# A change to a kernel

A Trainium2 kernel in raw Bass. Each change is traced through the code before it is run; then its result is given, and at the end why.

## The inputs

From the reference program:

~~~python
kernel_name = 'mk_gnn_resnorm_d4_gnn_r16_0a25a1'
~~~

The reference program's inputs, by name, type and shape:

~~~text
x: float32 [3125, 256]
src: int32 [53125]
dst: int32 [53125]
edge_type_3: int32 [53125]
edge_type_8: int32 [53125]
edge_weight: float32 [53125]
node_type_4: int32 [3125]
L0_gnn_W: float32 [256, 256]
L0_gnn_M: float32 [256, 256]
L1_gnn_W0: float32 [256, 256]
L1_gnn_al0: float32 [4, 64]
L1_gnn_ar0: float32 [4, 64]
L1_gnn_b0: float32 [256]
L1_gnn_W1: float32 [256, 256]
L1_gnn_al1: float32 [4, 64]
L1_gnn_ar1: float32 [4, 64]
L1_gnn_b1: float32 [256]
L2_gnn_W_Q: float32 [3, 4, 8, 32, 32]
L2_gnn_W_K: float32 [3, 4, 8, 32, 32]
L2_gnn_W_V: float32 [3, 4, 8, 32, 32]
L2_gnn_W_E: float32 [3, 3, 8, 32, 32]
L2_gnn_mu: float32 [3, 8, 3]
L2_gnn_Wo: float32 [3, 256, 256]
L2_gnn_bo: float32 [3, 256]
L2_gnn_ln1_g: float32 [3, 256]
L2_gnn_ln1_b: float32 [3, 256]
L2_gnn_ln2_g: float32 [3, 256]
L2_gnn_ln2_b: float32 [3, 256]
L2_gnn_w1: float32 [3, 256, 1024]
L2_gnn_b1: float32 [3, 1024]
L2_gnn_w2: float32 [3, 1024, 256]
L2_gnn_b2: float32 [3, 256]
L2_gnn_out_g: float32 [256]
L2_gnn_out_b: float32 [256]
L3_gnn_weight: float32 [8, 8192]
~~~

## The kernel

This version passes the check below. Parts that the changes do not touch are left out, as marked.

~~~python
from collections import namedtuple
from contextlib import ExitStack, contextmanager
import numpy as np
import concourse.bass as bass
from concourse import mybir
F32 = mybir.dt.float32
BF16 = mybir.dt.bfloat16
I32 = mybir.dt.int32
ALU = mybir.AluOpType
ACT = mybir.ActivationFunctionType
AX = mybir.AxisListType
P = 128
# ... lines 13 to 25 left out
PAIRS = (E + 255 * T) // 256
PAIRS += -PAIRS % 8
CH = 2 * PAIRS
BODY = 8
CHS = (E + (P - 1) * T) // P
# ... lines 31 to 33 left out
NW = CH // WC
NWS = -(-CHS // WC)
# ... lines 36 to 47 left out
Lay = namedtuple("Lay", "nw pair tile lo lo_row pen link")
# ... lines 49 to 57 left out
    def wait(self, at=None):
# ... lines 59 to 74 left out
def build(nc, io):
    out = io["out"]
    rec = nc.dram_tensor("rec", ((CHS + 2) * P, REC), F32, kind="Internal").ap()
    tab_y = nc.dram_tensor("tab_y", ((T + 1) * P, D), F32, kind="Internal").ap()
    tab_z = nc.dram_tensor("tab_z", (NP, W8), F32, kind="Internal").ap()
    tab_kv = nc.dram_tensor("tab_kv", (3 * NP, D + W8), F32, kind="Internal").ap()
    keep_x = nc.dram_tensor("keep_x", (P, T * D), F32, kind="Internal").ap()
    keep_h = nc.dram_tensor("keep_h", (P, T * D), F32, kind="Internal").ap()
    keep_i8 = nc.dram_tensor("keep_i8", (P, CHS), I32, kind="Internal").ap()
    keep_w = nc.dram_tensor("keep_w", (P, CHS), F32, kind="Internal").ap()
    keep_lo = nc.dram_tensor("keep_lo", (P, CHS), F32, kind="Internal").ap()
    keep_ts = nc.dram_tensor("keep_ts", (1, CHS), I32, kind="Internal").ap()
    lo_row_s = nc.dram_tensor("lo_row_s", (1, CHS * P), BF16, kind="Internal").ap()
    keep_lp = nc.dram_tensor("keep_lp", (P, CH), F32, kind="Internal").ap()
    keep_tp = nc.dram_tensor("keep_tp", (1, PAIRS), I32, kind="Internal").ap()
    keep_pen = nc.dram_tensor("keep_pen", (P, NW * (P + 1)), BF16, kind="Internal").ap()
    keep_link = nc.dram_tensor("keep_link", (P, NW * 2 * LH), BF16, kind="Internal").ap()
    lo_row_p = nc.dram_tensor("lo_row_p", (1, CH * P), BF16, kind="Internal").ap()
    tab_h = nc.dram_tensor("tab_h", (8 * NP, D), F32, kind="Internal").ap()
# ... lines 94 to 153 left out
    with ExitStack() as sorting:
# ... lines 155 to 278 left out
        with stage() as s:
# ... lines 280 to 324 left out
            py = s.ps("py", [P, 512])
# ... lines 326 to 334 left out
            with nc.Block() as blk:
# ... lines 336 to 471 left out
                def _(e):
                    L = Link(e, s_v)
                    nc.vector.memset(ty_i[:, :], 0).then_inc(s_tz, 1)
                    B = Link(e, s_vp)
                    nc.vector.tensor_reduce(tot[:, :], pref[:, :, 1:EJ + 1], AX.X, ALU.add).then_inc(s_tp, 1)
                    B.do(nc.vector.memset(zero[:, :], 0.0))
                    B.do(nc.vector.memset(send[:, 0:1], 0.0))
                    e.wait_ge(s_mp, 1)
                    B.step(nc.vector.tensor_scalar(chunks_i[:, :], pty[:, T:2 * T], float(P - 1), None, ALU.add))
                    B.step(nc.vector.tensor_scalar(chunks_i[:, :], chunks_i[:, :], 7, None, ALU.logical_shift_right))
                    B.step(nc.vector.tensor_copy(chunks[:, :], chunks_i[:, :]))
                    B.step(nc.vector.tensor_tensor_scan(send[:, 1:T + 1], zero[:, :], chunks[:, :], 0.0, ALU.add, ALU.add))
                    B.step(nc.vector.scalar_tensor_tensor(base[:, :], send[:, 0:T], float(P), pty[:, 0:T], ALU.mult, ALU.add))
                    for t in range(T):
                        B.do(nc.vector.tensor_tensor_scan(pref[:, t, 1:EJ], pref[:, t, 1:EJ], pref[:, t, 1:EJ],
                                                          base[:, t:t + 1], ALU.add, ALU.max))
                    B.do(nc.vector.tensor_copy(pref[:, :, 0], base[:, :]))
                    B.wait()
                    e.sem_inc(s_pr, 1)
                    e.wait_ge(s_tri, 4)
                    for u in range(NSORT):
# ... lines 493 to 495 left out
                        if u == 0:
                            e.wait_ge(s_up, 4)
                            B.do(nc.vector.tensor_tensor(own[:, 0, :], send[0:T, 1:T + 1], ident[0:T, 0:T], ALU.mult))
                            B.do(nc.vector.tensor_copy(qp_f[:, :], q_i[:, 0:PAIRS]))
                            B.step(nc.vector.tensor_copy(q_f[:, :], q_i[:, :]))
                            B.step(nc.vector.tensor_reduce(ends[:, 0:1], own[:, 0, :], AX.X, ALU.add))
                            nc.vector.tensor_scalar(q_f[:, :], q_f[:, :], ends[:, 0:1], None, ALU.is_ge).then_inc(s_qt, 1)
                        if u == 2:
                            e.wait_ge(s_qm, 1)
                            nc.vector.tensor_scalar(tiles_s[:, :], pty[0:1, 0:CHS], float(T - 1), None, ALU.min).then_inc(s_ts, 1)
                            B.step(nc.vector.tensor_scalar(pairs_i[:, :], chunks[:, :], 1.0, None, ALU.add))
                            B.step(nc.vector.tensor_scalar(pairs_i[:, :], pairs_i[:, :], 1, None, ALU.logical_shift_right))
                            B.step(nc.vector.tensor_copy(pairs[:, :], pairs_i[:, :]))
                            B.do(nc.vector.scalar_tensor_tensor(odd[:, :], pairs[:, :], 2.0, chunks[:, :], ALU.mult, ALU.subtract))
                            B.step(nc.vector.tensor_tensor_scan(pend[:, :], zero[:, :], pairs[:, :], 0.0, ALU.add, ALU.add))
                            B.step(nc.vector.tensor_tensor(own[:, 1, :], pend[0:T, :], ident[0:T, 0:T], ALU.mult))
                            B.step(nc.vector.tensor_reduce(ends[:, 1:2], own[:, 1, :], AX.X, ALU.add))
                            nc.vector.tensor_scalar(qp_f[:, :], qp_f[:, :], ends[:, 1:2], None, ALU.is_ge).then_inc(s_qp, 1)
                        if u == 4:
                            e.wait_ge(s_qn, 1)
                            nc.vector.tensor_scalar(tiles_p[:, :], ptp[0:1, 0:PAIRS], float(T - 1), None, ALU.min).then_inc(s_ts, 1)
                            for g in range(LG):
                                B.do(nc.vector.tensor_scalar(at[:, 0, g:g + 1], part_c[:, :], float(g * P), None, ALU.add))
                            B.wait()
                            B.do(nc.vector.tensor_scalar(at[:, 1, :], at[:, 0, :], 0.5, None, ALU.mult))
                            B.step(nc.vector.tensor_scalar(at[:, 2, :], at[:, 0, :], 1.0, 0.5, ALU.add, ALU.mult))
                        if u == 5:
                            for g in range(LG):
                                B.do(nc.vector.scalar_tensor_tensor(below[:, g, :], pend[:, :], at[:, 1, g:g + 1], odd[:, :],
                                                                    ALU.is_le, ALU.mult, accum_out=less[:, 0, g:g + 1]))
                                B.do(nc.vector.scalar_tensor_tensor(below[:, LG + g, :], pend[:, :], at[:, 2, g:g + 1], odd[:, :],
                                                                    ALU.is_equal, ALU.mult, accum_out=less[:, 1, g:g + 1]))
                            B.wait()
                            B.step(nc.vector.scalar_tensor_tensor(less[:, 1, :], less[:, 1, :], float(CH), less[:, 0, :],
                                                                  ALU.mult, ALU.subtract))
                            B.step(nc.vector.tensor_tensor(less[:, 1, :], less[:, 1, :], at[:, 0, :], ALU.add))
                            B.step(nc.vector.tensor_scalar(map_i[:, :], less[:, 1, :], float(CHS), None, ALU.min))
                        if u == 1:
                            e.wait_ge(s_ti, 32)
                            nc.vector.tensor_copy(ty_r[:, :], ty_i[:, :]).then_inc(s_tr, 1)
                        if u == 3:
                            e.wait_ge(s_tt, 1)
                            for t in range(NT):
                                L.do(nc.vector.tensor_scalar(masks[:, :, t], pty[:, 0:T], float(t), None, ALU.is_equal))
                        if last:
                            L.step(nc.vector.memset(drow[:, u % 2, SORT_J - 1, LASTCOL:EP], -1))
                        e.wait_ge(s_d[u % 2], u // 2 * 16 + 16)
                        for k in range(SORT_J):
                            L.do(nc.vector.scalar_tensor_tensor(eq[:, k, :], drow[:, u % 2, k, :], dcol[:, k:k + 1], tri[:, :],
                                                                ALU.is_equal, ALU.mult, accum_out=same[:, k:k + 1]))
                        e.wait_ge(s_l, u + 1)
                        L.step(nc.vector.tensor_tensor(sel[:, :, :], pl[:, 0:SORT_J * T].rearrange("p (j t) -> p j t", t=T),
                                                       oh_hi[:, j0:j0 + SORT_J, :], ALU.mult))
                        L.step(nc.vector.tensor_reduce(spos[:, :], sel[:, :, :], AX.X, ALU.add))
                        e.sem_inc(s_f, 1)
                        if last:
                            L.step(nc.vector.tensor_tensor(spos[:, SORT_J - 1:SORT_J], spos[:, SORT_J - 1:SORT_J], beyond[:, :],
                                                           ALU.add))
                        nc.vector.tensor_tensor(slot[:, j0:j0 + SORT_J], spos[:, :], same[:, :], ALU.add).then_inc(s_r, 1)
                    e.wait_ge(s_r, NSORT)
                @blk.gpsimd
                def _(e):
                    nc.gpsimd.memset(upper[:, :], 1.0).then_inc(s_up, 1)
                    nc.gpsimd.memset(ones[:, :], 1.0).then_inc(s_up, 1)
                    nc.gpsimd.iota(q_i[:, :], pattern=[[1, CHS]], base=0, channel_multiplier=0).then_inc(s_up, 1)
                    e.wait_ge(s_up, 3)
                    nc.gpsimd.affine_select(out=upper[:, :], in_=upper[:, :], compare_op=ALU.is_gt, fill=0.0,
                                            base=0, pattern=[[1, P]], channel_multiplier=-1).then_inc(s_up, 1)
                    nc.gpsimd.memset(tri[:, :], 1.0).then_inc(s_tri, 1)
                    e.wait_ge(s_tri, 1)
                    nc.gpsimd.affine_select(out=tri[:, :], in_=tri[:, :], compare_op=ALU.is_gt, fill=0.0, base=0,
                                            pattern=[[-1, EP]], channel_multiplier=1).then_inc(s_tri, 1)
                    nc.gpsimd.memset(beyond[:, :], 0.0).then_inc(s_tri, 1)
                    e.wait_ge(s_tri, 3)
                    nc.gpsimd.affine_select(out=beyond[:, :], in_=beyond[:, :], compare_op=ALU.is_gt, fill=float((CHS + 1) * P),
                                            base=LASTCOL, pattern=[[0, 1]], channel_multiplier=-1).then_inc(s_tri, 1)
                    for u in range(NSORT):
                        e.wait_ge(s_r, u + 1)
                        e.sem_inc(s_go, 1)
                        for j in range(u * SORT_J, (u + 1) * SORT_J):
                            nc.gpsimd.indirect_dma_start(
                                out=rec, out_offset=bass.IndirectOffsetOnAxis(ap=slot[:, j:j + 1], axis=0),
                                in_=R[:, j, :], in_offset=None).then_inc(s_out, 16)
                    e.wait_ge(s_out, 16 * EJ)
    acc = keep("acc", [P, T, W8])
    mine = keep("mine", [P, HD // 2, 2])
    one_r = keep("one_r", [1, P])
    neg_r = keep("neg_r", [1, HD])
    one_c = keep("one_c", [P, 1])
    neg_i = keep("neg_i", [P, P])
    def tables(es, pair):
        nw, n, steps_ = (NW, CH, PAIRS) if pair else (NWS, CHS, CHS)
        own = lambda name, shape, dt=F32: es.enter_context(nc.sbuf_tensor(nc.make_name(name, True), shape, dt))
        return Lay(nw, pair, own("tile_", [1, steps_], I32), own("lo_", [P, n]), lo_row_p if pair else lo_row_s,
                   own("pen", [P, nw, P + 1], BF16), own("link", [P, nw, 2 * LH], BF16))
    def tiles_at(engine, table, i, n):
        _, vals = nc.values_load_multi_w_load_instructions(
            table[0:1, bass.ds(i, n)], engines=[engine], min_val=0, max_val=T - 1,
            skip_runtime_bounds_check_because="they come from a minimum with T - 1")
        return vals
    def order(text):
        return [(x[0], int(x[1:] or 0)) for x in text.split()]
    ORDER_V_DOTS = order("s0 W0 P6 s1 R0 W1 P7 s2 t D1 s3 A0 R1 W2 D2 s4 A1 W3 D3 A2 s5 R2 A3 s6 A4 s7 R3 A5")
# ... lines 599 to 604 stand in the diff
        order_v = ORDER_V_DOTS if dots else ORDER_V_SUMS
        order_t = ORDER_T_DOTS if dots else ORDER_T_SUMS
        RW, LOB = 4, 3
        NQ, UC = WC // 4, 2 if lay.pair else 1
        NU, NB = WC // UC, 3 if dots else 5
        QU, HU = NU // NQ, NU // 2
        NEAR = WC - 4
        NP, NS = (2 * NQ, NU) if dots else (2, NQ)
        US = NU // NS
        quads = lambda w: NQ if lay.pair or w < nw - 1 else NQ // 2
        count = lambda w: QU * quads(w)
        units = lambda p: range(p * NU // 8, (p + 1) * NU // 8)
        with stage() as s:
            if dots:
                ring = s.sb("ring", [P, NEAR, (RW + 1) * W8])
                far = H[:, :, :].rearrange("p t d -> p (t d)")[:, 0:(WC - NEAR) * (RW + 1) * W8].rearrange("p (c x) -> p c x", c=WC - NEAR)
                def span(w, c0, c1, a, b):
                    o = w % RW * W8
                    if c1 <= NEAR:
                        return ring[:, c0:c1, o + a:o + b]
                    return far[:, c0 - NEAR:c1 - NEAR, o + a:o + b]
            else:
                ring = s.sb("ring", [P, RW, WC, row])
                def span(w, c0, c1, a, b):
                    return ring[:, w % RW, c0:c1, a:b]
            def one(w, c, a, b):
                return span(w, c, c + 1, a, b).rearrange("p c x -> p (c x)")
            oh = scratch[:, 0:2 * WC * P].rearrange("p (b c n) -> p b c n", b=2, c=WC)
            if dots:
                prod = scratch[:, 2 * WC * P:2 * WC * P + 2 * 4 * D].rearrange("p (k c d) -> p k c d", k=2, c=4)
            tail = scratch[:, scratch.shape[1] - 3 * P:]
            FR, S1 = tail[:, 0:2 * P], tail[:, 2 * P:3 * P]
            F, R = FR[:, 0:P], FR[:, P:2 * P]
            oht = s.sb("oht", [P, LOB, NHALF], BF16)
            scw = s.sb("scw", [P, 2, HD, WC])
            inF, inR, outF, outR = (s.sb(n, [P, 2, LH]) for n in ("inF", "inR", "outF", "outR"))
            colF, colR = (s.sb(n, [P, 32]) for n in ("colF", "colR"))
            dg = s.sb("dg", [P, 2])
            G = s.sb("G", [P, HD // 2, 2])
            gr = s.sb("gr", [1, HD])
            facs = s.sb("facs", [P, 2, HD])
            if plus is not None:
                bb = s.sb("bb", [P, D])
                s_bb = s.sem("bb")
            pq = [s.ps(f"pq{k}", [P, 512]) for k in range(3 if dots else 1)]
            pp = [s.ps(f"pp{k}", [P, 512]) for k in range(NB)]
            pc = s.ps("pc", [P, 512])
            px = s.ps("px", [P, 512])
            sc_t, ex_t = pc[:, 0:P], px[:, 2 * P:3 * P]
            ratio_row, fac = pc[0:1, 3 * P:3 * P + HD], pc[:, 3 * P + HD:3 * P + 2 * HD]
            (s_go, s_oh, s_ev, s_q, s_mul, s_red, s_T1, s_Gm, s_eg, s_T5, s_fac, s_fc, s_ex, s_m, s_pp,
             s_acc, s_d, s_ma, s_ab, s_ac, s_max) = (s.sem(n) for n in (
                 "go", "oh", "ev", "q", "mul", "red", "T1", "Gm", "eg", "T5", "fac", "fc", "ex", "m", "pp",
                 "acc", "d", "ma", "ab", "ac", "max"))
            s_mp, s_df, s_gr = s.sem("mp"), s.sem("df"), s.sem("gr")
            s_g = [[s.sem(f"g{b}{q}") for q in range(NQ)] for b in range(RW)]
            s_lo = [s.sem(f"lo{k}") for k in range(LOB)]
            with nc.Block() as blk:
                @blk.sync
                def _(e):
                    if plus is not None:
                        e.dma_start(bb[:, :], plus[1].unsqueeze(0).to_broadcast([P, D])).then_inc(s_bb, 16)
                    for k in range(2 * nw - (NQ - quads(nw - 1)) // 2):
                        if k >= LOB:
                            e.wait_ge(s_q, NP // 2 * (k - LOB + 1))
                        e.dma_start(oht[:, k % LOB, :], lo_row[:, k * NHALF:(k + 1) * NHALF].to_broadcast([P, NHALF])
                                    ).then_inc(s_lo[k % LOB], 16)
                @blk.gpsimd
                def _(e):
                    for w in range(nw):
                        for q in range(quads(w)):
                            if dots and w >= RW - 1:
                                e.wait_ge(s_pp, (w + 3 - RW) * NU + QU * (q + 1))
                            elif w >= RW:
                                e.wait_ge(s_pp, (w + 2 - RW) * NS + q + 1)
                            if dots and w:
                                e.wait_ge(s_mul, 3 + (w - 1) * NP + 2 * q + 2)
                            if w >= (1 if dots else RW):
                                e.sem_inc(s_go, 1)
                            for c in range(4 * q, 4 * q + 4):
                                nc.gpsimd.indirect_dma_start(
                                    out=one(w, c, 0, row), out_offset=None, in_=table,
                                    in_offset=bass.IndirectOffsetOnAxis(ap=idx[:, w * WC + c:w * WC + c + 1], axis=0)
                                    ).then_inc(s_g[w % RW][q], 16)
                @blk.tensor
                def _(e):
                    e.sem_inc(s_pp, 2 * NS)
                    def tiles(w):
                        return tiles_at(mybir.EngineType.PE, lay.tile, w * NU, QU * quads(w))
                    def qhalf(w, tl, p):
                        k = w * NP + p
                        e.wait_ge(s_ev, 2 * w + p // 4 + 1)
                        e.wait_ge(s_mul, k + 1)
                        for c in range(2 * p, 2 * p + 2):
                            lhs = oht[:, (2 * w + p // 4) % LOB, (c % 8) * P:(c % 8 + 1) * P]
                            for r in range(3):
                                last = nc.tensor.matmul(pq[k % 3][:, (c % 2) * D:(c % 2 + 1) * D], lhs,
                                                        Qs[:, bass.ds(tl[p], 1), r, :].rearrange("p a d -> p (a d)"),
                                                        start=(r == 0), stop=(r == 2))
                        last.then_inc(s_q, 1)
                    def qrows(w, tl, q):
                        if dots:
                            qhalf(w, tl, 2 * q)
                            qhalf(w, tl, 2 * q + 1)
                            return
                        e.wait_ge(s_ev, 2 * w + q // 2 + 1)
                        if q == 0:
                            e.wait_ge(s_red, w + 2)
                        for c in range(4 * q, 4 * q + 4):
                            lhs = oht[:, (2 * w + q // 2) % LOB, (c % 8) * P:(c % 8 + 1) * P]
                            last = nc.tensor.matmul(pq[0][:, c * 3 * HD:(c + 1) * 3 * HD], lhs,
                                                    Qs[:, bass.ds(tl[c], 1), :, :].rearrange("p a r d -> p (a r d)"),
                                                    start=True, stop=True)
                        if q % 2:
                            last.then_inc(s_q, 1)
                    def T1(w):
                        if w:
                            e.wait_ge(s_fc, w)
                        e.wait_ge(s_red, ((w + 1) * NQ + 2) if dots else w + 3)
                        nc.tensor.transpose(sc_t, scw[:, w % 2, :, :].rearrange("p h c -> p (h c)"), ident[:, :]).then_inc(s_T1, 1)
                    def ratio(w):
                        e.wait_ge(s_df, w + 1)
                        nc.tensor.matmul(ratio_row, one_c[:, :], G[:, :, :].rearrange("p k h -> p (k h)"),
                                         start=True, stop=True).then_inc(s_Gm, 1)
                    def T5(w):
                        e.wait_ge(s_eg, w + 1)
                        last = nc.tensor.transpose(ex_t, S1, ident[:, :])
                        if dots:
                            last.then_inc(s_T5, 1)
                    def factor(w):
                        e.wait_ge(s_gr, w + 1)
                        e.wait_ge(s_oh, 2 * w + 1)
                        first_row = oh[0:1, w % 2, 0, :]
                        nc.tensor.matmul(fac, one_r[:, :], one_r[:, 0:HD], start=True, stop=False)
                        nc.tensor.matmul(fac, first_row, neg_r[:, :], start=False, stop=False)
                        nc.tensor.matmul(fac, first_row, gr[:, :], start=False, stop=True).then_inc(s_fac, 1)
                    def agg(w, n):
                        if n % HU == 0:
                            e.wait_ge(s_oh, 2 * w + n // HU + 1)
                        if n == 0:
                            e.wait_ge(s_ex, w + 1)
                        if dots and n == NU - 1:
                            e.wait_ge(s_mp, w + 1)
                        elif n % QU == 0:
                            e.wait_ge(s_m, w * NQ + n // QU + 1)
                        e.wait_ge(s_acc, w * NU + n + 1)
                        for c in range(UC):
                            last = nc.tensor.matmul(pp[(w * NU + n) % NB][:, 0:W8], oh[:, w % 2, UC * n + c, :], one(w, UC * n + c, 0, W8),
                                                    start=(c == 0), stop=(c == UC - 1))
                        if n % US == US - 1:
                            last.then_inc(s_pp, 1)
                    tl = tiles(0)
# ... lines 757 to 763 stand in the diff
                                qrows(r, tl, p)
                            elif kind == "h" and 0 < r < nw:
                                qhalf(r, tl, p)
                            elif kind == "n" and r + 1 < nw:
                                qhalf(r + 1, tn, p)
                            elif kind == "G" and r >= 2:
                                for n in units(p):
                                    if n < count(r - 2):
                                        agg(r - 2, n)
                            elif kind == "C" and 0 < r <= nw:
                                {1: T1, 3: ratio, 4: T5, 5: factor}[p](r - 1)
                        tl = tn
                @blk.scalar
                def _(e):
                    def columns(k):
                        e.wait_ge(s_lo[k % LOB], 16 * (k // LOB + 1))
                        nc.scalar.activation(oht[:, k % LOB, :], oht[:, k % LOB, :], ACT.Abs, scale=-1.0, bias=part_c[:, :]
                                             ).then_inc(s_ac, 1)
                        e.wait_ge(s_ac, k + 1)
                        nc.scalar.activation(oht[:, k % LOB, :], oht[:, k % LOB, :], ACT.Relu, scale=-1.0, bias=1.0
                                             ).then_inc(s_ev, 1)
                    def rows(w, h):
                        e.wait_ge(s_pp, w * NS + NS // 2 * (h + 1))
                        for c in range(8 * h, 8 * h + 8):
                            last = nc.scalar.activation(oh[:, w % 2, c, :], iota_row[:, :], ACT.Abs, scale=-1.0,
                                                        bias=lo_s[:, w * WC + c:w * WC + c + 1])
                        last.then_inc(s_ab, 1)
                        e.wait_ge(s_ab, 2 * w + h + 1)
                        half = oh[:, w % 2, 8 * h:8 * h + 8, :]
                        nc.scalar.activation(half, half, ACT.Relu, scale=-1.0, bias=1.0).then_inc(s_oh, 1)
                    def own_share(w):
                        e.wait_ge(s_ex, w + 1)
                        for c in (WC - 2, WC - 1):
                            for h in range(HD):
                                v = one(w, c, h * HW, (h + 1) * HW)
                                last = nc.scalar.activation(v, v, ACT.Copy, scale=one(w, c, D + h, D + h + 1))
                        last.then_inc(s_mp, 1)
                    def weights(w):
                        e.wait_ge(s_df, w + 1)
                        nc.scalar.activation(S1, S1, ACT.Exp).then_inc(s_eg, 1)
                        e.wait_ge(s_Gm, w + 1)
                        nc.scalar.activation(gr[:, :], ratio_row, ACT.Exp).then_inc(s_gr, 1)
                        ex = ex_t.rearrange("p (h c) -> p c h", h=HD)
                        if dots:
                            e.wait_ge(s_T5, w + 1)
                            nc.scalar.copy(span(w, 0, NEAR, D, W8), ex[:, 0:NEAR, :])
                            nc.scalar.copy(span(w, NEAR, WC, D, W8), ex[:, NEAR:WC, :]).then_inc(s_ex, 1)
                        else:
                            e.wait_ge(s_fac, w + 1)
                            nc.scalar.copy(span(w, 0, WC, D, W8), ex).then_inc(s_ex, 1)
                            nc.scalar.copy(facs[:, w % 2, :], fac).then_inc(s_fc, 1)
                    def factors(w):
                        e.wait_ge(s_fac, w + 1)
                        nc.scalar.copy(facs[:, w % 2, :], fac).then_inc(s_fc, 1)
                    columns(0)
                    columns(1)
                    for r in range(nw + 2):
                        if 0 < r <= nw:
                            rows(r - 1, 0)
                        if dots and r >= 2:
                            factors(r - 2)
                        if r + 1 < nw:
                            columns(2 * r + 2)
                        if dots and r >= 2:
                            own_share(r - 2)
                        if r + 1 < nw and quads(r + 1) == NQ:
                            columns(2 * r + 3)
                        if 0 < r <= nw and quads(r - 1) == NQ:
                            rows(r - 1, 1)
                        if 0 < r <= nw:
                            weights(r - 1)
                @blk.vector
                def _(e):
                    C, M = Link(e, s_d), Link(e, s_ma)
                    e.sem_inc(s_mul, 3 if dots else 2)
                    e.sem_inc(s_red, 2)
                    e.sem_inc(s_acc, NB)
                    C.do(nc.vector.memset(inF[:, :, :], -BIG))
                    C.do(nc.vector.memset(inR[:, :, :], -BIG))
                    C.wait()
# ... lines 844 to 853 left out
                                                pq[k % 3][:, :].rearrange("p (c d) -> p c d", c=2), ALU.mult).then_inc(s_mul, 1)
                    def red(w, q):
                        e.wait_ge(s_mul, 3 + w * NP + 2 * q + 2)
                        nc.vector.tensor_reduce(scw[:, w % 2, :, 4 * q:4 * q + 4].rearrange("p h c -> p c h"),
                                                prod[:, q % 2, :, :].rearrange("p c (h x) -> p c h x", h=HD),
                                                AX.X, ALU.add).then_inc(s_red, 1)
                    def leaky(w):
                        for q in range(quads(w)):
                            e.wait_ge(s_g[w % RW][q], 64 * (w // RW + 1))
                        e.wait_ge(s_q, 2 * w + quads(w) // 2)
                        sc = scw[:, w % 2, :, :]
                        nc.vector.tensor_reduce(sc, pq[0][:, 0:3 * P].rearrange("p (c r h) -> p h c r", r=3, h=HD), AX.X, ALU.add
                                                ).then_inc(s_mul, 1)
                        e.wait_ge(s_mul, 2 * w + 3)
                        nc.vector.tensor_tensor(sc, span(w, 0, WC, at_k, at_k + HD).rearrange("p c h -> p h c"), sc, ALU.add
                                                ).then_inc(s_mul, 1)
                        e.wait_ge(s_mul, 2 * w + 4)
                        nc.vector.scalar_tensor_tensor(sc, sc, 0.2, sc, ALU.mult, ALU.max).then_inc(s_red, 1)
                    def residual(t):
                        if t == 0:
                            e.wait_ge(s_bb, 16)
                        nc.vector.tensor_tensor(H[:, t, :], plus[0][:, t, :], bb[:, :], ALU.add)
                    def D1(w):
                        C.base, C.n = c_base + w * c_per, 0
                        e.wait_ge(s_T1, w + 1)
                        C.do(nc.vector.tensor_tensor_scan(F, pen[:, w, 0:P], sc_t, -BIG, ALU.add, ALU.max))
                        C.do(nc.vector.tensor_tensor_scan(R[:, ::-1], pen[:, w, 1:P + 1][:, ::-1], sc_t[:, ::-1], -BIG,
                                                          ALU.add, ALU.max))
                    def D2(w):
                        C.wait()
                        C.do(nc.vector.transpose(at_c(inF, 2), two(FR[:, P - 1:P + 31])))
                        C.do(nc.vector.transpose(at_c(inR, 2), two(FR[:, P:P + 32])))
                        C.wait(3)
                        C.do(nc.vector.tensor_tensor_scan(flat(outF[:, :, :]), link[:, w, :], flat(inF[:, :, :]), -BIG,
                                                          ALU.add, ALU.max))
                        C.wait(4)
                        C.do(nc.vector.tensor_tensor_scan(flat(outR[:, :, :])[:, ::-1], link[:, w, :][:, ::-1],
                                                          flat(inR[:, :, :])[:, ::-1], -BIG, ALU.add, ALU.max))
                        C.wait(5)
                        C.do(nc.vector.transpose(two(colF[:, :]), at_c(outF, 1)))
                        C.wait(6)
                        C.do(nc.vector.transpose(two(colR[:, :]), at_c(outR, 3)))
                        C.do(nc.vector.tensor_copy(inF[:, :, 0], outF[:, :, 2 * WC]))
                        C.wait(7)
                        C.do(nc.vector.tensor_tensor_scan(F, pen[:, w, 0:P], sc_t, colF[:, 0:1], ALU.add, ALU.max))
                        C.do(nc.vector.tensor_tensor(dg[:, :], outF[:, :, 1], outR[:, :, 2], ALU.subtract))
                    def D3(w):
                        C.wait(10)
                        nc.vector.tensor_tensor_scan(R[:, ::-1], pen[:, w, 1:P + 1][:, ::-1], F[:, ::-1], colR[:, 0:1],
                                                     ALU.add, ALU.max).then_inc(s_max, 1)
                        C.wait(11)
                        nc.vector.scalar_tensor_tensor(G[:, :, :], bc(dg[:, :], 1, HD // 2), 0.0, mine[:, :, :], ALU.min, ALU.mult
                                                       )
                        e.wait_ge(s_max, w + 1)
                        nc.vector.tensor_tensor(S1, sc_t, R, ALU.subtract).then_inc(s_df, 1)
                        assert C.n == c_per, C.n
                    def rescale(w, tl):
                        M.base, M.n = w * m_per, 0
                        e.wait_ge(s_fc, w + 1)
                        e.wait_ge(s_acc, w * NU + NB)
                        fac = facs[:, w % 2, :]
                        a = acc[:, bass.ds(tl[0], 1), :].rearrange("p a d -> p (a d)")
                        av = a[:, 0:D].rearrange("p (h x) -> p h x", h=heads)
                        M.do(nc.vector.tensor_tensor(av, av, bc(fac[:, 0:heads], 2, D // heads), ALU.mult))
                        M.do(nc.vector.tensor_tensor(a[:, D:W8], a[:, D:W8], fac, ALU.mult))
                        assert M.n == m_per
                    def weigh(w, c0, c1):
                        if c0 == 0:
                            e.wait_ge(s_ex, w + 1)
                        v = span(w, c0, c1, 0, D).rearrange("p c (h x) -> p c h x", h=heads)
                        ex = ex_t.rearrange("p (h c) -> p c h", h=HD)[:, c0:c1, 0:heads]
                        return nc.vector.tensor_tensor(v, v, bc(ex, 3, D // heads), ALU.mult)
                    def add(w, tl, p):
                        if p == 0:
                            M.wait()
                        e.wait_ge(s_pp, (w + 2) * NS + p // US + 1)
                        e.wait_ge(s_acc, w * NU + (p + NB))
                        a = acc[:, bass.ds(tl[p], 1), :].rearrange("p a d -> p (a d)")
                        nc.vector.tensor_tensor(a, a, pp[(w * NU + p) % NB][:, 0:W8], ALU.add).then_inc(s_acc, 1)
                    def tiles(w):
# ... lines 934 to 940 stand in the diff
                                red(r, p)
                            elif kind == "L" and r < nw:
                                leaky(r)
                            elif kind == "B" and r < T:
                                residual(r)
                            elif kind == "D" and 0 < r <= nw:
                                (D1, D2, D3)[p - 1](r - 1)
                            elif kind == "W" and b >= 0 and p < quads(b):
                                weigh(b, 4 * p, 4 * p + (2 if dots and p == NQ - 1 else 4)).then_inc(s_m, 1)
                            elif kind == "P" and b >= 1:
                                add(b - 1, tl, p)
                            elif kind == "t" and b >= 0:
                                tl = tiles(b)
                                rescale(b, tl)
                            elif kind == "A" and b >= 0 and p < count(b):
                                add(b, tl, p)
                    for kind, p in order_v:
                        if kind == "P" and p < count(nw - 1):
                            add(nw - 1, tl, p)
                    e.wait_ge(s_acc, (nw - 1) * NU + count(nw - 1) + NB)
    RB = 4
    BP = BODY // 2
    def sum_edges(idx, table, lo_s, tile_, w_s=None, sort=None):
        with stage() as s:
            ring = s.sb("ring", [P, RB, BP, 2, D])
            oh = s.sb("oh", [P, RB, BODY, P])
            ab = s.sb("ab", [P, 2, BODY, P], BF16)
            pp = [s.ps(f"pp{k}", [P, 512]) for k in range(2 * BP)]
            s_oh, s_p, s_v, s_ab, s_rl, s_go = (s.sem(n) for n in ("oh", "p", "v", "ab", "rl", "go"))
            if sort:
                rt = s.sb("rt", [P, LG, P * REC])
                rtp = oh[:, :, :, :].rearrange("p b c e -> p b (c e)")
                dsth = rt[:, :, :].rearrange("p g e -> p (g e)")[:, 0:NW * HD * WC].rearrange("p (w h c) -> p w h c", h=HD, c=WC)
                dstc = s.sb("dstc", [P, NWS * WC])
                idx8_c = s.sb("idx8_c", [P, CHS], I32)
                w_c = s.sb("w_c", [P, CHS])
                dstp = s.sb("dstp", [P, CH])
                lop = s.sb("lop", [P, CH])
                pen_p = s.sb("pen_p", [P, NW, P + 1], BF16)
                link_p = s.sb("link_p", [P, NW, 2 * LH], BF16)
                change = s.sb("change", [P, P])
                lastd = s.sb("lastd", [1, NWS * WC])
                lastp = s.sb("lastp", [1, CH])
                conn = s.sb("conn", [1, CH])
                single = s.sb("single", [1, CH])
                row_l = s.sb("row_l", [1, NW, 2, LH], BF16)
                ones_r = s.sb("ones_r", [1, P], BF16)
                lo_b = s.sb("lo_b", [P, LG, P], BF16)
                lo_bp = s.sb("lo_bp", [P, LG, P], BF16)
                (s_in, s_ip, s_t, s_tp, s_w, s_gr, s_pv, s_y, s_yp, s_r, s_l, s_b, s_lo, s_lop, s_src, s_los, s_h, s_ld, s_lp, s_kt,
                 s_pn, s_x, s_xp) = (s.sem(n) for n in (
                     "in", "ip", "t", "tp", "w", "gr", "pv", "y", "yp", "r", "l", "b", "lo", "lop", "src", "los", "h", "ld", "lp", "kt",
                     "pn", "x", "xp"))
                bank_s, bank_p = -(-NWS // 4), -(-NW // 4)
                LW = 7
                part_s, part_p = -(-NWS // LW), -(-NW // LW)
                cut = (LG - 1) * P
                field = lambda r_, g, n, f: r_[0:n, g, :].rearrange("p (e f) -> p f e", f=REC)[:, f, :]
                assert bank_s < len(pp) and bank_p <= len(pp)
            s_g = [[s.sem(f"g{b}{k}") for k in range(BP)] for b in range(RB)]
            def bodies(e, n, fn):
                for u in range(n):
                    fn(u, u % RB, u // RB)
            with nc.Block() as blk:
                if sort:
                    @blk.sync
                    def _(e):
                        e.dma_start(rt[:, 0:LG - 1, :], rec[0:cut * P, :].rearrange("(g p e) f -> p g (e f)", g=LG - 1, p=P)
                                    ).then_inc(s_in, 16)
                        e.dma_start(rt[0:LNS[-1], LG - 1, :], rec[cut * P:CHS * P, :].rearrange("(p e) f -> p (e f)", e=P)
                                    ).then_inc(s_in, 16)
                        e.dma_start(tile_[:, :], keep_ts).then_inc(s_kt, 16)
                        e.wait_ge(s_lo, 1)
                        e.dma_start(lo_row_s[:, 0:cut * P].rearrange("o (g p e) -> p (o g) e", g=LG - 1, p=P), lo_b[:, 0:LG - 1, :]
                                    ).then_inc(s_r, 16)
                        e.dma_start(lo_row_s[:, cut * P:CHS * P].rearrange("o (p e) -> (o p) e", e=P), lo_b[0:LNS[-1], LG - 1, :]
                                    ).then_inc(s_r, 16)
                        e.wait_ge(s_y, 1)
                        e.dma_start(lastd[:, :], dstc[P - 1:P, :]).then_inc(s_ld, 16)
                        e.dma_start(keep_i8, idx8_c[:, :]).then_inc(s_r, 16)
# ... lines 1021 to 1054 left out
                def _(e):
                    if sort:
# ... lines 1057 to 1081 left out
                        for nw, parts, at in ((NWS, part_s, 0), (NW, part_p, part_s)):
                            e.wait_ge(s_l, 2 if at else 1)
                            for k in range(parts):
                                n = min(LW, nw - LW * k)
# ... lines 1086 to 1136 left out
                def _(e):
                    if sort:
                        pen, link = sort.pen, sort.link
                        L = Link(e, s_w)
                        for a, nw in ((pen, NWS), (pen_p, NW)):
# ... lines 1142 to 1170 left out
                        def breaks(a, nw, k, at):
                            n = min(4, nw - 4 * k)
# ... lines 1173 to 1178 left out
                        def rows(nw):
                            for k in range(2):
                                at = row_l[:, 0:nw, k, 1:LH - 1].rearrange("o w (c two) -> o w c two", two=2)
                                for n, v in ((0, conn), (1, single)):
                                    L.do(nc.vector.tensor_scalar(at[:, :, :, n], v[:, 0:nw * WC].rearrange("o (w c) -> o w c", c=WC), -BIG,
# ... lines 1184 to 1186 left out
                        def spread(a, nw, parts, at):
                            for k in range(parts):
                                n = min(LW, nw - LW * k)
# ... lines 1190 to 1368 left out
    NE, HW = 3, D // HD
    KW = (2 + NE) * HW
    HALFS = range(2)
    NR = 8
    FB = 4 * D // P
    HBANKS = [range(0, 3), range(3, 6), range(6, 8)]
    def dense_stage(l, nxt, Qs=None, idx8_i=None, w_s=None, lay=None, lo_s=None, tile_=None):
        front, end = l is not None, nxt is None
        with stage() as s:
# ... lines 1378 to 1429 left out
            else:
                NHS = 5
                W3 = s.sb("W3", [P, 2, NR, HW])
# ... lines 1433 to 1449 left out
            with nc.Block() as blk:
                @blk.sync
                def _(e):
# ... lines 1453 to 1488 left out
                    else:
# ... lines 1490 to 1494 left out
                        for c in range(4):
                            for h in HALFS:
                                a = io["L3_gnn_weight"].rearrange("r (b i o) -> b i r o", b=HD, i=HW)[4 * h + c]
                                e.dma_start(W3[c * HW:(c + 1) * HW, h, :, :], a).then_inc(s_w3, 16)
# ... lines 1499 to 1570 left out
                def _(e):
                    def A(t):
# ... lines 1573 to 1575 left out
                        elif t >= 1:
# ... lines 1577 to 1580 left out
                    def B(t):
# ... lines 1582 to 1586 left out
                        elif t >= 1:
# ... lines 1588 to 1592 left out
                    def C(t):
# ... lines 1594 to 1596 left out
                        elif ok(t + 2):
# ... lines 1598 to 1647 left out
                    def FX(t):
# ... lines 1649 to 1651 left out
                        elif ok(t + 5):
# ... lines 1653 to 1658 left out
                    def GX(t):
# ... lines 1660 to 1665 left out
                        for h in HALFS:
                            for c in range(4):
                                g = slice(c * HW, (c + 1) * HW)
                                last = nc.tensor.matmul(p3[c][:, h * D:(h + 1) * D], xx[g, t % 2, h * P:(h + 1) * P],
                                                        W3[g, h, :, :].rearrange("p r x -> p (r x)"), start=True, stop=True)
                                if h:
                                    last.then_inc(s_g3, 1)
                    for u in steps_:
# ... lines 1674 to 1686 left out
                        if front:
# ... lines 1688 to 1693 left out
                            if ok(u - 1):
                                B(u - 1)
# ... lines 1696 to 2042 left out
def kernel(**inputs):
# ... lines 2044 to 2047 left out
    for name in _INS:
        a = np.ascontiguousarray(inputs[name])
        arrays[f"in_{name}"] = a
        io[name] = nc.dram_tensor(f"in_{name}", a.shape, mybir.dt.from_np(a.dtype), kind="ExternalInput").ap()
    io["out"] = nc.dram_tensor("out_0", (N, D), F32, kind="ExternalOutput").ap()
# ... lines 2053 to 2055 left out
~~~

## The check

Each version is built for the chip and then run in the instruction-level simulator with its race detector on. The run must end, and the outputs must be finite and agree with the reference within bounds. A version can fail by a data race, a semaphore race, a deadlock, NaN or inf, wrong values, a read of memory that it has not written, or a refusal by the build. The simulator fills memory that was never written with NaN and refuses most reads of bytes that still belong to an earlier tile.

## Change 1, to the kernel above

~~~diff
--- before.py
+++ after.py
@@ -599,6 +599,10 @@
     ORDER_V_SUMS = order("W0 P12 P13 W1 P14 P15 W2 t D1 A0 A1 D2 A2 W3 A3 D3 A4 A5 B A6 A7 A8 A9 A10 A11 L")
     ORDER_T_DOTS = order("l G0 C1 h3 G1 h4 G2 h5 h6 G3 h7 G4 C3 C4 G5 C5 n0 G6 n1 G7 n2")
     ORDER_T_SUMS = order("l G0 C1 G1 Q0 Q1 G2 Q2 Q3 G3 G4 C3 G5 C4 C5 G6 G7")
+    LAST_V_DOTS = order("D1 W0 D2 P6 W1 D3 P7 t W2 A0 A1 W3 A2 A3 A4 A5")
+    LAST_V_SUMS = order("D1 W0 D2 P12 P13 W1 D3 P14 P15 t W2 A0 A1 A2 W3 A3 A4 A5 B A6 A7 A8 A9 A10 A11")
+    SOON_V_SUMS = order("W0 P12 P13 W1 P14 P15 W2 t D1 A0 A1 D2 A2 W3 A3 D3 L A4 A5 B A6 A7 A8 A9 A10 A11")
+    LAST_T = order("C1 G0 G1 G2 C3 G3 C4 C5 G4 G5 G6 G7")
     def attend(Qs, heads, row, at_k, idx, table, scratch, lay, plus=None):
         dots = heads == HD
         nw, pen, link, lo_s, lo_row = lay.nw, lay.pen, lay.link, lay.lo, lay.lo_row
@@ -757,7 +761,7 @@
                     for q in range(NQ):
                         qrows(0, tl, q)
                     for r in range(nw + 2):
-                        for kind, p in order_t:
+                        for kind, p in (LAST_T if r == nw else order_t):
                             if kind == "l" and r + 1 < nw:
                                 tn = tiles(r + 1)
                             elif kind == "Q" and 0 < r < nw and p < quads(r):
@@ -934,7 +938,13 @@
                         return tiles_at(mybir.EngineType.DVE, lay.tile, w * NU, QU * quads(w))
                     for r in range(nw + 2):
                         b = r - 2
-                        for kind, p in order_v:
+                        if r == nw:
+                            now = LAST_V_DOTS if dots else LAST_V_SUMS
+                        elif r == nw - 1 and not dots:
+                            now = SOON_V_SUMS
+                        else:
+                            now = order_v
+                        for kind, p in now:
                             if kind == "s" and r < nw:
                                 dot(r, p)
                             elif kind == "R" and r < nw:
~~~

### Trace

1. Hunks in order.
 - Hunk 1 adds `LAST_V_DOTS`, `LAST_V_SUMS`, `SOON_V_SUMS` and `LAST_T`. These are order strings only; no buffer or semaphore is new.
 - Hunk 2: PE walks `LAST_T` in trip r = nw, for both the dots and the sums variant. This moves T1, ratio, T5 and factor (banks `pc`, `px`) among the `agg` units (banks `pp[..]`).
 - Hunk 3: DVE walks `LAST_V_*` in trip r = nw, and `SOON_V_SUMS` in trip r = nw-1 without dots. This moves D1/D2/D3 (`pc`), weigh (`px`, ring), add (`pp`, `acc`) and leaky (`pq[0]`, `scw`).

2. Constants. W0..W3 give NQ = 4, so WC = 16, and HD = P/WC = 8. Orders with A0..A5, P6, P7 fit NU = 8 with UC = 2 (dots: QU = 2, NS = 8, US = 1, NB = 3). Orders with A0..A11, P12..P15 fit NU = 16 (sums: QU = 4, NS = 4, US = 4, NB = 5).

3. Are any steps lost from the lists? At r = nw, `s`, `R`, `L` are guarded by `r < nw`; `l` and `n` by `r + 1 < nw`; `Q`, `h` by `r < nw`. All are dead there, so their omission changes nothing. LAST_V_DOTS holds W0-3, P6-7, t, D1-3, A0-5. LAST_V_SUMS holds W0-3, P12-15, t, D1-3, A0-11, B. SOON_V_SUMS holds the old set including L. LAST_T holds G0-7 and C1, C3, C4, C5. All are complete.

4. SOON_V_SUMS moves L ahead of A4. Can leaky(nw-1) wait on something behind those adds? It waits `s_q`, incremented by Q1 of PE trip nw-1, which sits before G3. The unit before G3 that needs most is G2, n = 5: `s_acc` >= w*16+6 with 5 seeded, so add A0, which precedes L. Gathers for nw-1 are gated by `s_pp` of much older trips. No cycle arises. Its write goes to `scw[:, (nw-1) % 2]`, while T1(nw-2) read the other half. This move is sound.

5. T1 first in PE trip nw: is `pc` free? `T1(nw-1)` waits `s_fc` >= nw-1, so the earlier `fac` has been copied out, and all of `s_red` for nw-1. The last reader of the old `sc_t` is the subtract carrying `s_df`, and PE already waited for `s_df` >= nw-1 in `ratio(nw-2)`. In dots the `s_fc` comes from `factors(nw-2)` in scalar trip nw, behind `rows(nw-1, 0)`, which needs `s_pp` >= (nw-1)*8+4: 16 seeded, so agg(nw-3, 3), a trip earlier. T1 can start, and nothing is overwritten.

6. Deadlock, dots, trip nw, w = nw-2. DVE: D1 needs T1; W0 needs `s_ex` nw-1, done; D2; P6 needs agg(nw-3, 6), done; W1; D3; P7; t needs `s_fc` nw-1, done; W2; A0 needs agg(w, 0). PE: G0 needs W0 and `s_acc` w*8+1 (old A5); G1 needs P6; G2 needs W1 and P7; C3 needs D3; G3 needs `s_acc` w*8+4, that is 3 seeded plus adds through A0 of w; C4 needs `s_eg`. In this trip DVE needs C4 only for A4 and A5, which follow D3. The trip advances.

7. Deadlock, sums. G0 covers n = 0, 1, G1 2, 3, G2 4, 5, G3 6, 7. n = 5 needs A0, n = 7 needs `s_acc` w*16+8, adds through A2. A0 needs `s_pp` (w+2)*4+1, raised by n = 3. That unit is in G1, ahead of G2. It advances too.

8. Who holds `px` across C4? `ex_t` is `px[:, 2 * P:3 * P]`, a single copy. T5(nw-1) writes it with `nc.tensor.transpose(ex_t, S1, ident[:, :])`, after only `e.wait_ge(s_eg, w + 1)`. The readers for the previous window are the weighs: `ex = ex_t.rearrange(...)[:, c0:c1, 0:heads]`, run as W0..W3 of b = nw-2 in this same DVE trip. What orders W3(nw-2) before T5(nw-1)?
 - In the old dots list, "W3 D3" placed W3 before D3 on DVE; D3 raised `s_df`, scalar's Exp followed it, and `s_eg` followed Exp. In the old sums list W3 likewise came before D3.
 - In LAST_V_DOTS the tail is "D3 P7 t W2 A0 A1 W3". W2 and W3 now follow D3, so `s_eg` covers neither.

9. Does another wait close it? PE's chain before C4 is C1, G0, G1, G2, C3, G3. For dots the s_m waits are at n = 0 (W0) and n = 2 (W1); n = 3 has no s_m wait. The strongest is G3's `s_acc`, which covers A0. A0 lies after W2 on DVE, so W2 is covered. A1 and W3 come after A0, so W3 is not covered. G4 (n = 4) and G6 (n = 6), whose s_m wait is for W3, stand after C4 in LAST_T.

10. The scalar side: could `s_eg` of nw depend on W3? Trip nw runs `rows(nw-1, 0)`, `factors(nw-2)`, `own_share(nw-2)` (waits `s_ex` nw-1), `rows(nw-1, 1)` (`s_pp` >= (nw-1)*8+8, agg(nw-3, 7)), then `weights(nw-1)`: `s_df` and Exp. None touches W3's `s_m`. So no path orders weigh(nw-2, 12, 14) reading `px` before T5(nw-1) writing `px`.

11. Same question in sums. LAST_V_SUMS: "D3 P14 P15 t W2 A0 A1 A2 W3". G3's n = 7 needs adds through A2, which is the item just before W3. The s_m wait for W3 is at n = 12, in G6, behind C4. The hole is the same there. The skill page on PSUM states that TensorE and VectorE on one bank and quadrant at the same time raise a collision, and that PSUM should be guarded by semaphore per bank; here the bytes themselves overlap as well.

12. Could it instead be wrong values first? If T5 landed early, W3 would scale columns 12.. by the unwritten next window's weights. But the unordered pair of accesses exists on any schedule, and a race detector is on. The remaining places (rescale's `facs[:, w % 2, :]`, ring slots) have waits on `s_fc` or distinct slots.

13. Weighing: the counts admit no deadlock, no operand changes form, and L moves safely. The one fault is the single `ex_t` buffer: W3 of window nw-2 was moved behind D3, while T5 of window nw-1 was left ahead of the s_m wait that covers W3. It appears in both variants. The forecast is a data race in PSUM bank `px` between PE's transpose and DVE's weigh; finite wrong values would be the less likely report.

Verdict before the run: it fails with a data race (chance of passing: 4 in 100).

### Result

The version failed with a data race.

~~~text
PsumBankConflict: PSUM bank conflict (core 0): PE WRITE(px_14277) and the earlier DVE READ(px_14277) both use PSUM bank 7, partitions 0-31, and nothing orders them: the earlier instruction is DVE instruction #2370 and engine PE is only synchronized with DVE instructions through #2369.
Prior Instruction I-28579 : DVE TensorTensor out=[dt.float32@ring_14255_set+11616:[[16896, 128], [264, 4], [1, 256]]] in=[dt.float32@ring_14255_set+11616:[[16896, 128], [264, 4], [1, 256]], dt.float32@px_14277_set+268:[[512, 128], [1, 4], [16, 4], [0, 64]]] op=AluOpType.mult  update:S[m_14291]++1
Current Instruction I-21434 :  PE Matmult wait:S[eg_14286]>=28 out=[dt.float32@px_14277_set+256:[[512, 128], [1, 128]]] in=[dt.float32@ident_set:[[128, 128], [1, 128]], dt.float32@scratch_14254_set+4352:[[4480, 128], [1, 128]]] start_tensor_calc=True stop_tensor_calc=True is_transpose=True tile_size=(128, 128) tile_position=(0, 0) 
~~~

## Trying a fix

Steps 8 and 11 found it: with four heads and columns 12 to 15, DVE #2370 is the sums `W3`, and PE reaches only #2369, `A2`. The write waits `eg` >= 28, so it is T5(27) and nw = 28. T5 itself should wait on `s_m`, which cures `dots` too.

~~~diff
--- before.py
+++ after.py
@@ -732,4 +732,6 @@
                                          start=True, stop=True).then_inc(s_Gm, 1)
                     def T5(w):
+                        if w:
+                            e.wait_ge(s_m, w * NQ)
                         e.wait_ge(s_eg, w + 1)
                         last = nc.tensor.transpose(ex_t, S1, ident[:, :])
~~~

Windows before w are full, so `s_m` reaches w * NQ exactly when `W3` of w-1 is done. In the last trip `W3` stands behind `A1` (dots) or `A2` (sums), which need units up to n = 1 or n = 3, all before `C4`; no cycle. In other trips `W3` already precedes `D3`, so the wait is met. The scalar copies into the ring are covered by `s_ex` at G0. A hidden fault in the moved orders is the remaining risk. Chance of passing: 90 in 100.

The patched version passed the check.

The pass confirms that a wait for W3 ahead of the transpose closes the reported hole; the patched version was not run on a chip. The patch cures the fault: earlier trips already had that order. It gives up the overlap of W3 with `C4` in the last trip. The dots half was never reported or tested alone. Moving "C4 C5" behind G6 in `LAST_T` would be another place to mend.

## Why change 1 failed

The Trainium skill's PSUM page gives the deciding rule: TensorE and VectorE in one bank and quadrant at the same time raise `PSUM_COLLISION`, so their accesses need a semaphore between them. In the passing kernel "W3 A3 D3" (sums) and "W3 D3" (dots) gave the order through D3's `s_df` and Exp's `s_eg`. A chip could be harmed, by collision or by W3 reading window 27's data (not run).

The trace in hindsight. Steps 8, 9 and 11 decided it: `px` holds one `ex_t`, D3 now precedes W3, and PE's last wait before C4 stops at A2 in sums and at A0 in dots. The message confirms step 11 to the instruction.

Two sentences are loose. Step 8 names only the weighs as readers of the old `ex_t`; the `nc.scalar.copy` calls in `weights` read it too. They are covered by the `s_ex` wait at n = 0 and by the next window's Exp, which follows them on the same engine. Step 12 calls the next window's weights unwritten, although a T5 that landed early would just have written them.

The first result settles the sums hole. The dots hole of step 9, with A1 and W3 uncovered, follows from the code but the message does not show it; the patched version closes it too, since both variants share `T5`. Its pass also bears out steps 4, 6 and 7 on the moved L and on deadlock. No deciding step rested on left-out lines.

To carry over. When reordering work lists of two engines around a PSUM buffer that exists once, list every reader of its old contents and check that the next writer is ordered after each of them, by its own wait or by one ahead of it on its engine. In the kernel before the change, W3 ahead of D3 gave this protection; in the sums variant G4 and G5 ahead of C4 gave it too, since their `s_acc` waits cover adds A3 to A6, which follow W3. Change 1 removed both. The patched version restores neither order and makes `T5` itself wait on `s_m`, so the protection no longer depends on the lists.
